# A change to a kernel

A Trainium2 kernel in raw Bass. Each change is traced through the code before it is run; then its result is given, and at the end why.

## The inputs

The reference program's inputs, by name, type and shape:

~~~text
x: float32 [6250, 256]
src: int32 [100000]
dst: int32 [100000]
edge_attr_128: float32 [100000, 128]
edge_attr_64: float32 [100000, 64]
L0_gnn_W1_l: float32 [256, 256]
L0_gnn_b1: float32 [256]
L0_gnn_W1_r: float32 [256, 256]
L0_gnn_W2_l: float32 [256, 256]
L0_gnn_b2: float32 [256]
L0_gnn_W2_r: float32 [256, 256]
L1_gnn_W1: float32 [320, 256]
L1_gnn_b1: float32 [256]
L1_gnn_W2: float32 [256, 256]
L1_gnn_b2: float32 [256]
L1_gnn_Wg: float32 [320, 256]
L1_gnn_bg: float32 [256]
L1_gnn_gamma: float32 [256]
L1_gnn_beta: float32 [256]
L2_gnn_W1: float32 [256, 128]
L2_gnn_b1: float32 [128]
L2_gnn_g1: float32 [128]
L2_gnn_be1: float32 [128]
L2_gnn_W2: float32 [128, 64]
L2_gnn_b2: float32 [64]
L2_gnn_g2: float32 [64]
L2_gnn_be2: float32 [64]
L2_gnn_Wfc: float32 [448, 256]
L2_gnn_bfc: float32 [256]
L3_gnn_Wn: float32 [256, 256]
L3_gnn_bn: float32 [256]
L3_gnn_We: float32 [256, 128]
L3_gnn_be: float32 [256]
L3_gnn_attn: float32 [1, 1, 256]
~~~

## The kernel

This version passes the check below. Parts that the changes do not touch are left out, as marked.

~~~python
import itertools
from contextlib import ExitStack
import concourse.bass as bass
from concourse import mybir
ALU = mybir.AluOpType
ACT = mybir.ActivationFunctionType
F32 = mybir.dt.float32
F32R = mybir.dt.float32r
I32 = mybir.dt.int32
AX_X = mybir.AxisListType.X
P = 128
QUAD = 4
# ... lines 13 to 18 left out
def ceil_div(a, b):
    return -(-a // b)
# ... lines 21 to 29 left out
    def sem(name):
        sems.append(nc.alloc_semaphore(name))
        return sems[-1]
# ... lines 33 to 38 left out
def hold(eng, held):
    eng.sem_inc(held, 1)
def chain(eng, sem, start=0):
    count = [0]
    def link(ins):
        count[0] += 1
        ins.then_inc(sem, 1)
        eng.wait_ge(sem, start + count[0])
# ... lines 47 to 49 left out
        sb, ps, sem = scope(nc, ctx)
# ... lines 51 to 75 left out
def step_tables(nc, k, src, dst, tiles_dram):
    T, C = k.T, k.NSTEP_PAD // P
    full = k.E // P
    whole = full // P
# ... lines 80 to 82 left out
    with ExitStack() as ctx:
        sb, ps, sem = scope(nc, ctx)
# ... lines 85 to 102 left out
        cleared, loaded, consts, counted, summed = (sem(n) for n in ("tab_cleared", "tab_loaded", "tab_consts", "tab_counted", "tab_summed"))
        placed, spread, rows_ready, rows_stored = (sem(n) for n in ("tab_placed", "tab_spread", "tab_rows_ready", "tab_rows_stored"))
        steps_ready, gathered, rel_ready, turned, link_s = (sem(n) for n in ("tab_steps_ready", "tab_gathered", "tab_rel_ready", "tab_turned", "tab_dve_chain"))
        block = ctx.enter_context(nc.Block())
        @block.sync
        def _(sp):
            sp.wait_ge(cleared, 1)
            for i, a in enumerate((dst, src)):
                sp.dma_start(raw[:, 0:whole, i, :], a[0:whole * P * P].rearrange("(c p l) -> p c l", p=P, l=P)).then_inc(loaded, 16)
                sp.dma_start(raw[0:some, whole, i, :], a[whole * P * P:full * P].rearrange("(p l) -> p l", l=P)).then_inc(loaded, 16)
                sp.dma_start(raw[some:some + 1, whole, i, :], a[k.E - P:k.E].unsqueeze(0)).then_inc(loaded, 16)
# ... lines 114 to 116 left out
        def _(pool):
# ... lines 118 to 127 left out
            for c in range(C):
                pool.indirect_dma_start(out=picked[:, c, :], out_offset=None, in_=tiles_dram,
                                        in_offset=bass.IndirectOffsetOnAxis(ap=t_of_i[:, c:c + 1], axis=0)).then_inc(gathered, 16)
        @block.vector
        def _(v):
# ... lines 133 to 137 left out
            link(v.tensor_tensor(dup[:, :], dup[:, :], dup2[:, :], ALU.mult))
# ... lines 139 to 143 left out
            v.tensor_tensor(rows[:, whole, 0, :], rows[:, whole, 0, :], dup[:, :], ALU.add).then_inc(rows_ready, 1)
# ... lines 145 to 154 left out
            v.scalar_tensor_tensor(cnt[:, :], cnt[:, :], 1.0, hi[:, :], ALU.add, ALU.mult).then_inc(counted, 1)
            v.wait_ge(counted, 1)
            v.wait_ge(summed, 1)
            link(v.tensor_copy(incl[:, :], p_small[:, 0:C]))
            link(v.tensor_tensor(start[:, :], cnt[:, :], incl[:, :], ALU.subtract))
            v.tensor_tensor(start[:, :], start[:, :], lo[:, :], ALU.add).then_inc(placed, 1)
# ... lines 161 to 163 left out
            for c in range(C):
                link(v.tensor_scalar(junk[:, :], incl_r[:, :], tile_no[:, c:c + 1], 0.0, ALU.is_le, ALU.add, accum_out=t_of[:, c:c + 1]))
            link(v.tensor_scalar(t_of[:, :], t_of[:, :], float(T - 1), None, ALU.min))
            for c in range(C):
                link(v.scalar_tensor_tensor(junk[:, :], all_no[:, :], t_of[:, c:c + 1], start_r[:, :], ALU.is_equal, ALU.mult, accum_out=b_of[:, c:c + 1]))
            v.tensor_copy(t_of_i[:, :], t_of[:, :]).then_inc(steps_ready, 1)
            link(v.tensor_tensor(b_of[:, :], b_of[:, :], tile_no[:, :], ALU.add))
            link(v.tensor_scalar(b128[:, :], b_of[:, :], float(P), None, ALU.mult))
            link(v.tensor_scalar(b_in[:, :], b_of[:, :], float(k.NB - 1), 0.0, ALU.min, ALU.max))
            link(v.tensor_scalar(base[:, :], t_of[:, :], float(P), float(k.E - P), ALU.mult, ALU.min))
            v.wait_ge(gathered, 16 * C)
# ... lines 175 to 184 left out
        def _(pe):
            pe.wait_ge(consts, 2)
            pe.wait_ge(counted, 1)
            for c in range(C):
                last = pe.matmul(p_small[:, c:c + 1], upto[:, :], cnt[:, c:c + 1], start=True, stop=(c == 0))
                for d in range(c):
                    last = pe.matmul(p_small[:, c:c + 1], k.ones[:, :], cnt[:, d:d + 1], start=False, stop=(d == c - 1))
            last.then_inc(summed, 1)
            def spread_rows(i, a):
                for c in range(C):
                    last = pe.matmul(p_rows[:, i, c * P:(c + 1) * P], a[:, c:c + 1].to_broadcast([P, P]), k.ident[:, :], start=True, stop=True)
                return last
# ... lines 197 to 200 left out
            for c in range(C):
                for i in range(2):
                    last = pe.transpose(p_rows[:, i, c * P:(c + 1) * P], picked[:, c, i * P:(i + 1) * P], k.ident[:, :])
            last.then_inc(turned, 1)
# ... lines 205 to 207 left out
def layer_norm_stats(nc, k, name, src_of, rstd, shift):
    with ExitStack() as ctx:
        sb, ps, sem = scope(nc, ctx)
        st = sb("st", [P, k.NB, 6])
        mean, half, var = sb("mean", [P, k.NB]), sb("half", [P, k.NB]), sb("var", [P, k.NB])
# ... lines 213 to 215 left out
        def _(v):
            link = chain(v, link_s)
            with v.Fori(0, k.NB // 2) as j:
# ... lines 219 to 221 left out
            link(v.tensor_tensor(mean[:, :], st[:, :, 1], st[:, :, 4], ALU.add))
            link(v.tensor_tensor(half[:, :], st[:, :, 1], st[:, :, 4], ALU.subtract))
            link(v.tensor_tensor(var[:, :], st[:, :, 2], st[:, :, 5], ALU.add))
            link(v.tensor_scalar(half[:, :], half[:, :], 0.5, None, ALU.mult))
            link(v.tensor_tensor(half[:, :], half[:, :], half[:, :], ALU.mult))
            link(v.tensor_scalar(var[:, :], var[:, :], 1.0 / k.D, EPS, ALU.mult, ALU.add))
            v.tensor_tensor(var[:, :], var[:, :], half[:, :], ALU.add).then_inc(var_ready, 1)
            v.wait_ge(std_ready, 1)
            link(v.reciprocal(rstd[:, :], var[:, :]))
            link(v.scalar_tensor_tensor(shift[:, :], mean[:, :], -0.5, rstd[:, :], ALU.mult, ALU.mult))
# ... lines 232 to 235 left out
def norm_relu(nc, k, name, table=None):
    with ExitStack() as ctx:
        sb, ps, sem = scope(nc, ctx)
# ... lines 239 to 241 left out
        with nc.Block() as block:
            @block.scalar
            def _(act):
                with act.Fori(0, k.NB // 2) as j:
                    for u in range(2):
                        b = 2 * j + u
                        act.activation(k.H[:, bass.ds(b, 1), 0:k.D], k.X[:, bass.ds(b, 1), :], ACT.Relu,
                                       bias=shift[:, bass.ds(b, 1)], scale=rstd[:, bass.ds(b, 1)]).then_inc(normed, 1)
                act.wait_ge(normed, k.NB)
            if table is not None:
                @block.gpsimd
                def _(pool):
                    pool.memset(k.H[:, :, k.D:k.D + 2], 1.0).then_inc(ones_set, 1)
                @block.sync
                def _(sp):
                    sp.wait_ge(normed, k.NB)
                    sp.wait_ge(ones_set, 1)
                    sp.dma_start(table.rearrange("(b p) w -> p b w", p=P), k.H[:, :, :]).then_inc(stored, 16)
                    sp.wait_ge(stored, 16)
def node_product(nc, k, name, loads, width, row, stage, finish):
    with ExitStack() as ctx:
        sb, ps, sem = scope(nc, ctx)
# ... lines 264 to 269 left out
        w_loaded = sem(f"{name}_w_loaded")
# ... lines 271 to 280 left out
        def stage_loop(eng, f):
            with eng.Fori(0, rounds) as j:
                for u in range(2):
                    eng.wait_ge(turned_p[u], j)
                    f(eng, inb[u], 2 * j + u).then_inc(staged[u], 1)
        def finish_one(eng, j, u):
            eng.wait_ge(product[u], j + 1)
            if extra:
                eng.wait_ge(stored[u], 16 * j)
            fin(eng, p_out[u], 2 * j + u, out_sb[u] if extra else None).then_inc(finished[u], 1)
        @block.sync
        def _(sp):
            for to, of in dmas:
                sp.dma_start(to, of).then_inc(w_loaded, 16)
            if extra:
                with sp.Fori(0, rounds) as j:
# ... lines 297 to 302 left out
        def _(pe):
            pe.wait_ge(w_loaded, 16 * len(dmas))
            with pe.Fori(0, rounds) as j:
                for u in range(2):
# ... lines 307 to 309 left out
                    for c, (K, _) in enumerate(weights):
                        last = pe.transpose(p_turn[u][0:K, c * P:(c + 1) * P], inb[u][:, at:at + K], k.ident[:, :])
                        at += K
                    last.then_inc(turned_p[u], 1)
                for u in range(2):
                    pe.wait_ge(copied[u], j + 1)
                    pe.wait_ge(finished[u], j)
                    for c, (K, w) in enumerate(weights):
                        last = pe.matmul(p_out[u][:, 0:width], turned[u][0:K, c * P:(c + 1) * P], w,
                                         start=(c == 0), stop=(c == chunks - 1 and bias is None))
                    if bias is not None:
                        last = pe.matmul(p_out[u][:, 0:width], k.ones[0:1, :], bias, start=False, stop=True)
                    last.then_inc(product[u], 1)
        Ks = [K for K, _ in weights]
        @block.scalar
        def _(act):
            with act.Fori(0, rounds) as j:
                for u in range(2):
                    act.wait_ge(turned_p[u], j + 1)
                    act.wait_ge(product[u], j)
                    n_full = sum(K == P for K in Ks)
                    last = act.copy(turned[u][:, 0:n_full * P], p_turn[u][:, 0:n_full * P])
                    for c, K in enumerate(Ks):
                        if K != P:
                            last = act.copy(turned[u][0:K, c * P:(c + 1) * P], p_turn[u][0:K, c * P:(c + 1) * P])
                    last.then_inc(copied[u], 1)
                if fin_engine == "scalar":
                    for u in range(2):
                        finish_one(act, j, u)
            if fin_engine == "scalar":
                for u in range(2):
                    act.wait_ge(finished[u], rounds)
        @block.gpsimd
        def _(pool):
            if "gpsimd" in stage:
                stage_loop(pool, stage["gpsimd"])
        @block.vector
        def _(v):
            with v.Fori(0, rounds) as j:
                if "vector" in stage:
                    for u in range(2):
                        v.wait_ge(turned_p[u], j)
                        stage["vector"](v, inb[u], 2 * j + u).then_inc(staged[u], 1)
                if fin_engine == "vector":
                    for u in range(2):
                        finish_one(v, j, u)
            if fin_engine == "vector":
                for u in range(2):
                    v.wait_ge(finished[u], rounds)
# ... lines 359 to 373 stand in the diff
    else:
        eng.wait_ge(used[q - back + Q], j + 1)
def index_feed(act, k, idx, index_ready, gathered, j, q, Q):
    if not_zero(j):
        act.wait_ge(gathered[q], 16 * QUAD * j)
    act.copy(idx[:, q * QUAD:(q + 1) * QUAD], k.srcS[:, bass.ds((j * Q + q) * QUAD, QUAD)]).then_inc(index_ready[q], 1)
def gather_quad(pool, k, table, G, idx, index_ready, rows_used, gathered, j, q, per=1):
    pool.wait_ge(index_ready[q], j + 1)
    pool.wait_ge(rows_used[q], per * (j + 1))
    hold(pool, k.held)
    for i in range(q * QUAD, (q + 1) * QUAD):
        pool.indirect_dma_start(out=G[:, i, :], out_offset=None, in_=table,
                                in_offset=bass.IndirectOffsetOnAxis(ap=idx[:, i:i + 1], axis=0)).then_inc(gathered[q], 16)
def pick_matrix(v, k, out, s, op=ALU.is_equal):
    return v.tensor_tensor(out, k.iota[:, :].unsqueeze(1).to_broadcast([P, QUAD, P]),
                           k.drelS[:, bass.ds(s, QUAD)].unsqueeze(2).to_broadcast([P, QUAD, P]), op)
def blocks_of(eng, k, s):
    _, values = k.nc.values_load_multi_w_load_instructions(
        k.blkT[0:1, bass.ds(s, QUAD)], engines=(eng.engine,), min_val=0, max_val=k.NB - 1,
        skip_runtime_bounds_check_because="step_tables clips the blocks to 0 .. NB - 1")
    return values
def load_attributes(sp, k, ea, ea_in, ea_loaded, j, q, Q):
    _, first_edges = k.nc.values_load_multi_w_load_instructions(
        k.baseT[0:1, bass.ds((j * Q + q) * QUAD, QUAD)], engines=(sp.engine,), min_val=0, max_val=k.E - P,
        skip_runtime_bounds_check_because="step_tables clips the tiles' first edges to 0 .. E - P")
    for r, at in enumerate(first_edges):
        sp.dma_start(ea_in[:, q * QUAD + r, :], ea[bass.ds(at, P), :]).then_inc(ea_loaded[q], 16)
def not_zero(n):
    return not isinstance(n, int) or n > 0
def sum_pass(nc, k, name, table, W, lo):
    Q = 4
    bodies = k.NSTEP // (Q * QUAD)
    with ExitStack() as ctx:
        sb, ps, sem = scope(nc, ctx)
        G = sb("G", [P, Q * QUAD, table.shape[1]])
        S = sb("S", [P, 2, QUAD, P])
        idx = sb("idx", [P, Q * QUAD], I32)
        psum = ps("p_sum", [P, 2, QUAD, 512])
        index_ready = [sem(f"{name}_index_ready{q}") for q in range(Q)]
        gathered = [sem(f"{name}_gathered{q}") for q in range(Q)]
        summed = [sem(f"{name}_summed{q}") for q in range(Q)]
        picks_ready, added = sem(f"{name}_picks_ready"), sem(f"{name}_added")
        block = ctx.enter_context(nc.Block())
        @block.scalar
        def _(act):
            for q in range(Q):
                index_feed(act, k, idx, index_ready, gathered, 0, q, Q)
            with act.Fori(0, bodies) as j:
                for q in range(Q):
                    index_feed(act, k, idx, index_ready, gathered, j + 1, q, Q)
        @block.gpsimd
        def _(pool):
            with pool.Fori(0, bodies) as j:
                for q in range(Q):
                    gather_quad(pool, k, table, G, idx, index_ready, summed, gathered, j, q)
        @block.tensor
        def _(pe):
            for s in summed:
                pe.sem_inc(s, 1)
            with pe.Fori(0, bodies) as j:
                for q in range(Q):
                    n = Q * j + q
                    pe.wait_ge(picks_ready, n + 1)
                    pe.wait_ge(gathered[q], 16 * QUAD * (j + 1))
                    pe.wait_ge(added, (n + 1) * QUAD)
                    for r in range(QUAD):
                        last = pe.matmul(psum[:, q % 2, r, 0:W], S[:, q % 2, r, :], G[:, q * QUAD + r, 0:W], start=True, stop=True)
                    last.then_inc(summed[q], 1)
        @block.vector
        def _(v):
            v.memset(k.AGG[:, :, lo:lo + W], 0.0).then_inc(added, 2 * QUAD)
            def step(quads):
                now, then = quads
                if then is not None:
                    j, q = then
                    wait_used(v, summed, j, q, Q, 2)
                    pick_matrix(v, k, S[:, q % 2, :, :], (Q * j + q) * QUAD).then_inc(picks_ready, 1)
                if now is not None:
                    j, q = now
                    n = Q * j + q
                    b = blocks_of(v, k, n * QUAD)
                    v.wait_ge(summed[q], j + 2)
                    for r in range(QUAD):
                        v.wait_ge(added, (n + 2) * QUAD + r)
                        v.tensor_tensor(rows_of(k.AGG, b[r], lo, lo + W), rows_of(k.AGG, b[r], lo, lo + W),
                                        psum[:, q % 2, r, 0:W], ALU.add).then_inc(added, 1)
            pipelined(v, bodies, Q, step, 1)
            v.wait_ge(added, 2 * QUAD + k.NSTEP)
# ... lines 462 to 468 stand in the diff
        S = sb("S", [P, QUAD, P])
        idx = sb("idx", [P, 2 * QUAD], I32)
        ea_in = sb("ea_in", [P, 2 * QUAD, A])
        parts = sb("parts", [P, QUAD, 2, A], F32R)
        partsT = sb("partsT", [P, QUAD * P], F32R)
        pre = sb("pre", [P, QUAD, 2 * D])
        gate = sb("gate", [P, 2, QUAD, D])
        coreT = sb("coreT", [P, 2, QUAD * P])
        msg = sb("msg", [P, QUAD, D])
        w_in = sb("w_in", [P, 2 * D])
        w_high, w_low = sb("w_high", [P, 2 * D], F32R), sb("w_low", [P, 2 * D], F32R)
        w2, ones2 = sb("w2", [P, 2, D]), sb("ones2", [2, P], F32R)
        b2_in, b2_high = sb("b2_in", [2, D]), sb("b2_high", [2, D], F32R)
        b2_parts = sb("b2_parts", [2, D], F32R)
        p_partsT = ps("p_partsT", [P, QUAD * P])
        p_pre = ps("p_pre", [P, 2, 2 * D])
# ... lines 485 to 645 stand in the diff
            v.tensor_copy(w_high[:, :], w_in[:, :]).then_inc(w_split, 1)
            v.tensor_copy(b2_high[:, :], b2_in[:, :]).then_inc(w_split, 1)
# ... lines 648 to 666 stand in the diff
    v.wait_ge(b2_chain, 1)
    v.tensor_scalar(b2_in[:, :], b2_in[:, :], k.ident[0:2, 1:2], None, ALU.mult).then_inc(b2_chain, 1)
    v.wait_ge(b2_chain, 2)
    v.scalar_tensor_tensor(b2_parts[:, :], b2_high[:, :].bitcast(F32), k.ident[0:2, 0:1], b2_in[:, :],
                           ALU.mult, ALU.add).then_inc(w_split, 1)
def attention_pass(nc, k, name, table, ea, v_row):
    D, A = k.D, ea.shape[1]
    W, Q = D + 1, 4
    bodies = k.NSTEP // (Q * QUAD)
    with ExitStack() as ctx:
        sb, ps, sem = scope(nc, ctx)
        G = sb("G", [P, Q * QUAD, D + 2])
        idx = sb("idx", [P, Q * QUAD], I32)
        ea_in = sb("ea_in", [P, Q * QUAD, A])
        masked = sb("masked", [P, 2, QUAD, P])
        weightT = sb("weightT", [P, 2, QUAD, P])
        weight = sb("weight", [P, 2, QUAD, P])
        minus_top = sb("minus_top", [P, k.NB])
        dot, logit = sb("dot", [P, 2, QUAD]), sb("logit", [P, 2, QUAD])
        step_top = sb("step_top", [P, 2, QUAD])
        minus, rise, scale = sb("minus", [P, 2, QUAD]), sb("rise", [P, 2, QUAD]), sb("scale", [P, 2, QUAD])
        p_turn = ps("p_turn", [P, 2, QUAD, P])
        p_back = ps("p_back", [P, 2, QUAD, P])
        p_sum = ps("p_sum", [P, QUAD, 512])
        index_ready = [sem(f"{name}_index_ready{q}") for q in range(Q)]
        gathered = [sem(f"{name}_gathered{q}") for q in range(Q)]
        ea_loaded = [sem(f"{name}_ea_loaded{q}") for q in range(Q)]
        logits_ready = [sem(f"{name}_logits_ready{q}") for q in range(Q)]
        summed = [sem(f"{name}_summed{q}") for q in range(Q)]
        masked_ready, turned, turned_back, weight_ready = (sem(f"{name}_{n}") for n in ("masked_ready", "turned", "turned_back", "weight_ready"))
        exp_ready, added = sem(f"{name}_exp_ready"), sem(f"{name}_added")
# ... lines 698 to 701 left out
        def _(sp):
            with sp.Fori(0, bodies) as j:
                for q in range(Q):
                    sp.wait_ge(logits_ready[q], j + 1)
                    load_attributes(sp, k, ea, ea_in, ea_loaded, j, q, Q)
            for q in range(Q):
                sp.wait_ge(ea_loaded[q], 16 * QUAD * bodies)
        @block.gpsimd
        def _(pool):
            with pool.Fori(0, bodies) as j:
                for q in range(Q):
                    gather_quad(pool, k, table, G, idx, index_ready, summed, gathered, j, q, QUAD)
        @block.tensor
        def _(pe):
            def turn(j, q):
# ... lines 717 to 719 left out
                for r in range(QUAD):
                    last = pe.transpose(p_turn[:, q % 2, r, :], masked[:, q % 2, r, :], k.ident[:, :])
                last.then_inc(turned, 1)
            def turn_back(j, q):
                n = Q * j + q
                pe.wait_ge(weight_ready, n + 1)
                for r in range(QUAD):
                    pe.wait_ge(exp_ready, (n + 2) * QUAD + r + 1)
                    last = pe.transpose(p_back[:, q % 2, r, :], weightT[:, q % 2, r, :], k.ident[:, :])
                last.then_inc(turned_back, 1)
            def sums(j, q):
                n = Q * j + q
                pe.wait_ge(weight_ready, n + 3)
                for r in range(QUAD):
                    pe.wait_ge(added, (n + 1) * QUAD + r + 1)
                    pe.matmul(p_sum[:, r, 0:W], weight[:, q % 2, r, :], G[:, q * QUAD + r, 0:W], start=True, stop=True).then_inc(summed[q], 1)
            def step(quads):
                now, then, later = quads
                if now is not None:
                    sums(*now)
                if later is not None:
                    turn(*later)
                if then is not None:
                    turn_back(*then)
            for s in summed:
                pe.sem_inc(s, QUAD)
            pe.sem_inc(turned, 2)
            pe.sem_inc(turned_back, 2)
            pipelined(pe, bodies, Q, step, 2)
        @block.scalar
        def _(act):
            def copy_weights(j, q):
                n = Q * j + q
                act.wait_ge(turned_back, n + 3)
                if q >= 2:
                    act.wait_ge(summed[q - 2], QUAD * (j + 2))
                else:
                    act.wait_ge(summed[q + 2], QUAD * (j + 1))
                act.copy(weight[:, q % 2, :, :], p_back[:, q % 2, :, :]).then_inc(weight_ready, 1)
            def mask(j, q):
                n = Q * j + q
                act.wait_ge(logits_ready[q], j + 2)
                for r in range(QUAD):
                    last = act.activation(masked[:, q % 2, r, :], masked[:, q % 2, r, :], ACT.Identity,
                                          bias=logit[:, q % 2, r:r + 1], scale=-BIG)
                last.then_inc(masked_ready, 1)
            def exps(j, q):
                n = Q * j + q
                act.wait_ge(tops_ready, n + 1)
                act.wait_ge(added, (n + 1) * QUAD)
# ... lines 770 to 774 left out
            def step(quads):
                now, then, later = quads
                if now is not None:
                    copy_weights(*now)
                    index_feed(act, k, idx, index_ready, gathered, now[0] + 1, now[1], Q)
                if later is not None:
                    mask(*later)
                if then is not None:
                    exps(*then)
            act.sem_inc(masked_ready, 2)
            act.sem_inc(weight_ready, 2)
            act.sem_inc(exp_ready, 2 * QUAD)
            for q in range(Q):
                index_feed(act, k, idx, index_ready, gathered, 0, q, Q)
            pipelined(act, bodies, Q, step, 2)
        @block.vector
        def _(v):
            for x in logits_ready:
                v.sem_inc(x, 1)
            v.memset(minus_top[:, :], -FLOOR).then_inc(top_set, 1)
            v.memset(k.AGG[:, :, 0:W], 0.0).then_inc(added, 2 * QUAD)
            def logits(j, q):
                n = Q * j + q
                v.wait_ge(gathered[q], 16 * QUAD * (j + 1))
                v.wait_ge(ea_loaded[q], 16 * QUAD * (j + 1))
                v.wait_ge(turned, n + 1)
                for r in range(QUAD):
                    i = q * QUAD + r
                    ins = v.tensor_tensor_reduce(ea_in[:, i, :], ea_in[:, i, :], v_row, 1.0, G[:, i, D + 1:D + 2],
                                                 ALU.mult, ALU.add, dot[:, q % 2, r:r + 1])
                ins.then_inc(dots_ready, 1)
                pick_matrix(v, k, masked[:, q % 2, :, :], n * QUAD, ALU.not_equal)
                v.wait_ge(dots_ready, n + 1)
                v.scalar_tensor_tensor(logit[:, q % 2, :], dot[:, q % 2, :], 0.01, dot[:, q % 2, :], ALU.mult, ALU.max).then_inc(logits_ready[q], 1)
# ... lines 809 to 812 left out
            def raise_top(j, q, r, b):
# ... lines 814 to 819 left out
                v.tensor_scalar(rise[:, q % 2, r:r + 1], step_top[:, q % 2, r:r + 1], top, 0.0, ALU.add, ALU.max)
                minus_ready = v.tensor_scalar(minus[:, q % 2, r:r + 1], step_top[:, q % 2, r:r + 1], -1.0, top, ALU.mult, ALU.min)
                if r == QUAD - 1:
                    minus_ready.then_inc(tops_ready, 1)
                v.tensor_scalar(top, step_top[:, q % 2, r:r + 1], -1.0, top, ALU.mult, ALU.min).then_inc(top_set, 1)
            def add(j, q, r, b):
# ... lines 826 to 828 left out
                v.wait_ge(summed[q], QUAD * (j + 1) + r + 1)
                v.wait_ge(added, (n + 2) * QUAD + r)
                v.scalar_tensor_tensor(rows_of(k.AGG, b, 0, W), rows_of(k.AGG, b, 0, W), scale[:, q % 2, r:r + 1],
                                       p_sum[:, r, 0:W], ALU.mult, ALU.add).then_inc(added, 1)
            def step(quads):
                now, then, later = quads
                if then is not None:
                    step_maxima(*then)
                if later is not None:
                    logits(*later)
                if then is not None:
                    b_then = blocks_of(v, k, (Q * then[0] + then[1]) * QUAD)
                if now is not None:
                    b_now = blocks_of(v, k, (Q * now[0] + now[1]) * QUAD)
                for r in range(QUAD):
                    if then is not None:
                        raise_top(*then, r, b_then[r])
                    if now is not None:
                        add(*now, r, b_now[r])
            pipelined(v, bodies, Q, step, 2)
            v.wait_ge(added, 2 * QUAD + k.NSTEP)
# ... lines 850 to 853 left out
def store_table(nc, k, name, table, of):
    with ExitStack() as ctx:
        sb, ps, sem = scope(nc, ctx)
        stored = sem(f"{name}_stored")
        with nc.Block() as block:
            @block.sync
            def _(sp):
                sp.dma_start(table.rearrange("(b p) w -> p b w", p=P), of).then_inc(stored, 16)
                sp.wait_ge(stored, 16)
def degrees(nc, k):
    with ExitStack() as ctx:
        sb, ps, sem = scope(nc, ctx)
        deg, plus = sb("deg", [P, k.NB]), sb("plus", [P, k.NB])
        link_s, plus_ready, root_ready = sem("deg_dve_chain"), sem("deg_plus_ready"), sem("deg_root_ready")
        with nc.Block() as block:
            @block.vector
            def _(v):
                link = chain(v, link_s)
                link(v.tensor_scalar(deg[:, :], k.AGG[:, :, k.D], 1.0, None, ALU.max))
                v.tensor_scalar(plus[:, :], k.AGG[:, :, k.D], 1.0, None, ALU.add).then_inc(plus_ready, 1)
# ... lines 874 to 880 left out
def gated_output(nc, k, gamma, beta):
    D = k.D
    with ExitStack() as ctx:
        sb, ps, sem = scope(nc, ctx)
# ... lines 885 to 887 left out
        layer_norm_stats(nc, k, "gout", lambda b: rows_of(k.H, b, 0, D), rstd, shift)
# ... lines 889 to 909 left out
def graph_norm(nc, k, name, lo, W, own, b, gain, beta):
    nbu, rest = k.NBU, k.N - (k.NBU - 1) * P
    Z, T = k.AGG[:, :, lo:lo + W], k.AGG[:, :, own:own + W]
    with ExitStack() as ctx:
        sb, ps, sem = scope(nc, ctx)
# ... lines 915 to 937 left out
        def _(v):
# ... lines 939 to 942 left out
            v.tensor_tensor(Z, Z, every_block(b_row[:, :], k.NB), ALU.add).then_inc(z_ready, 1)
# ... lines 944 to 946 left out
            v.tensor_tensor(T, Z, Z, ALU.mult).then_inc(sq_ready, 1)
            v.wait_ge(col_sums, 2)
            v.tensor_scalar(var[:, :], p_var[:, 0:W], 1.0 / k.N, EPS, ALU.mult, ALU.add).then_inc(var_ready, 1)
# ... lines 950 to 955 left out
def attention_constants(nc, k, attn, We, be, v_row, attn_row, const):
    D, A = We.shape
    with ExitStack() as ctx:
        sb, ps, sem = scope(nc, ctx)
# ... lines 960 to 973 left out
        def _(pe):
# ... lines 975 to 977 left out
            for c in range(D // P):
                last = pe.matmul(p_v[:, A:A + 1], a_col[:, c:c + 1].to_broadcast([P, P]), be_col[:, c:c + 1],
                                 start=(c == 0), stop=(c == D // P - 1))
            last.then_inc(made, 1)
# ... lines 982 to 987 left out
def attention_output(nc, k, out):
    D = k.D
    full, rest = k.N // P, k.N - k.N // P * P
    with ExitStack() as ctx:
        sb, ps, sem = scope(nc, ctx)
# ... lines 993 to 996 left out
        def _(v):
# ... lines 998 to 1001 left out
            v.scalar_tensor_tensor(k.X[:, :, :], k.AGG[:, :, 0:D], 0.0, k.X[:, :, :], ALU.max, ALU.add).then_inc(done, 1)
# ... lines 1003 to 1008 left out
def gnn(nc, x, src, dst, edge_attr_128, edge_attr_64,
# ... lines 1010 to 1015 left out
    k.N, k.D = x.shape
# ... lines 1017 to 1020 left out
    k.NSTEP = ceil_div(k.T + k.NBU - 1, 4 * QUAD) * 4 * QUAD
    k.NSTEP_PAD = ceil_div(k.NSTEP + 4 * QUAD, P) * P
    D, NB = k.D, k.NB
# ... lines 1024 to 1032 left out
        sb, ps, sem = scope(nc, ctx)
# ... lines 1034 to 1042 left out
        k.H = sb("H", [P, NB, D + 2])
# ... lines 1044 to 1122 left out
        sb_in, _, sem_in = scope(nc, inner)
# ... lines 1124 to 1146 left out
def turn_weights(nc, k, W, wT):
    n, m = W.shape
    with ExitStack() as ctx:
        sb, ps, sem = scope(nc, ctx)
# ... lines 1151 to 1158 left out
        def _(pe):
            pe.wait_ge(loaded, 16)
            for c in range(m // P):
                for a in range(n // P):
                    last = pe.transpose(p_w[:, c, a * P:(a + 1) * P], w_in[:, a, c * P:(c + 1) * P], k.ident[:, :])
            last.then_inc(turned, 1)
# ... lines 1165 to 1192 left out
~~~

## The check

Each version is built for the chip and then run in the instruction-level simulator with its race detector on. The run must end, and the outputs must be finite and agree with the reference within bounds. A version can fail by a data race, a semaphore race, a deadlock, NaN or inf, wrong values, a read of memory that it has not written, or a refusal by the build. The simulator fills memory that was never written with NaN and refuses most reads of bytes that still belong to an earlier tile.

## Change 1, to the kernel above

~~~diff
--- before.py
+++ after.py
@@ -359,15 +359,16 @@
 def rows_of(buf, b, lo, hi):
     return buf[:, bass.ds(b, 1), lo:hi].rearrange("p b d -> p (b d)")
 def after(j, q, Q, by=1):
-    return (j, q + by) if q + by < Q else (j + 1, q + by - Q)
+    return j + (q + by) // Q, (q + by) % Q
 def pipelined(eng, bodies, Q, step, depth):
     for lead in range(depth):
-        step([None] * (depth - lead) + [(0, i) for i in range(lead + 1)])
-    with eng.Fori(0, bodies - 1) as j:
+        step([None] * (depth - lead) + [after(0, i, Q, 0) for i in range(lead + 1)])
+    whole = bodies - ceil_div(depth, Q)
+    with eng.Fori(0, whole) as j:
         for q in range(Q):
-            step([(j, q)] + [after(j, q, Q, by) for by in range(1, depth + 1)])
-    for q in range(Q):
-        step([(bodies - 1, q + by) if q + by < Q else None for by in range(depth + 1)])
+            step([after(j, q, Q, by) for by in range(depth + 1)])
+    for n in range(whole * Q, bodies * Q):
+        step([after(0, n + by, Q, 0) if n + by < bodies * Q else None for by in range(depth + 1)])
 def wait_used(eng, used, j, q, Q, back):
     if q - back >= 0:
         eng.wait_ge(used[q - back], j + 2)
@@ -462,7 +463,8 @@
 def edge_mlp_pass(nc, k, name, table, ea, W1, Wg, W2, b2):
     D, A = k.D, ea.shape[1]
     assert 2 * A == P
-    bodies = k.NSTEP // (2 * QUAD)
+    Q = 2
+    bodies = k.NSTEP // (Q * QUAD)
     with ExitStack() as ctx:
         sb, ps, sem = scope(nc, ctx)
         G = sb("G", [P, 2 * QUAD, 2 * D])
@@ -485,161 +487,182 @@
         p_coreT = ps("p_coreT", [P, 2, QUAD * P])
         p_core = ps("p_core", [P, QUAD, D])
         p_sum = ps("p_sum", [P, 2, D])
-        two = range(2)
-        index_ready = [sem(f"{name}_index_ready{h}") for h in two]
-        gathered = [sem(f"{name}_gathered{h}") for h in two]
-        ea_loaded = [sem(f"{name}_ea_loaded{h}") for h in two]
-        pre_added = [sem(f"{name}_pre_added{h}") for h in two]
-        (w_loaded, w_split, high_ready, parts_ready, parts_turned, partsT_ready, pre_summed, pre_out, gate_out,
-         core_turned, coreT_ready, core_out, msg_ready, picks_ready, pair_summed, added, b2_chain) = (sem(f"{name}_{n}") for n in (
-             "w_loaded", "w_split", "high_ready", "parts_ready", "parts_turned", "partsT_ready", "pre_summed", "pre_out",
-             "gate_out", "core_turned", "coreT_ready", "core_out", "msg_ready", "picks_ready", "pair_summed", "added", "b2_chain"))
+        index_ready = [sem(f"{name}_index_ready{h}") for h in range(Q)]
+        gathered = [sem(f"{name}_gathered{h}") for h in range(Q)]
+        ea_loaded = [sem(f"{name}_ea_loaded{h}") for h in range(Q)]
+        high_ready, picks_ready, parts_ready, parts_turned, partsT_ready, gate_out, core_turned, coreT_ready = (
+            sem(f"{name}_{n}") for n in ("high_ready", "picks_ready", "parts_ready", "parts_turned", "partsT_ready", "gate_out",
+                                         "core_turned", "coreT_ready"))
+        pre_added = [sem(f"{name}_pre_added{h}") for h in range(Q)]
+        pre_summed, core_out, summed, added, msg_ready = (sem(f"{name}_{n}") for n in ("pre_summed", "core_out", "summed", "added", "msg_ready"))
+        w_loaded, w_split, b2_chain = (sem(f"{name}_{n}") for n in ("w_loaded", "w_split", "b2_chain"))
         block = ctx.enter_context(nc.Block())
         @block.sync
         def _(sp):
-            for half in two:
+            for half in range(2):
                 for i, w in enumerate((W1, Wg)):
                     sp.dma_start(w_in[half * A:(half + 1) * A, i * D:(i + 1) * D], w[D:D + A, :]).then_inc(w_loaded, 16)
             sp.dma_start(w2[:, :, :], W2.rearrange("(c p) n -> p c n", p=P)).then_inc(w_loaded, 16)
             sp.dma_start(b2_in[:, :], b2.partition_broadcast(2)).then_inc(w_loaded, 16)
             with sp.Fori(0, bodies) as j:
-                for h in two:
-                    sp.wait_ge(parts_ready, 2 * j + h + 1)
-                    load_attributes(sp, k, ea, ea_in, ea_loaded, j, h, 2)
-            for h in two:
+                for h in range(Q):
+                    sp.wait_ge(parts_ready, Q * j + h + 1)
+                    load_attributes(sp, k, ea, ea_in, ea_loaded, j, h, Q)
+            for h in range(Q):
                 sp.wait_ge(ea_loaded[h], 16 * QUAD * bodies)
         @block.gpsimd
         def _(pool):
             with pool.Fori(0, bodies) as j:
-                for h in two:
-                    gather_quad(pool, k, table, G, idx, index_ready, pre_added, gathered, j, h)
+                for h in range(Q):
+                    gather_quad(pool, k, table, G, idx, index_ready, pre_added, gathered, j, h, QUAD)
         @block.tensor
         def _(pe):
-            def core_gate(j, h):
-                n = 2 * j + h
+            def turn_parts(j, h):
+                n = Q * j + h
                 pe.wait_ge(parts_ready, n + 3)
-                if not_zero(n):
-                    pe.wait_ge(partsT_ready, n)
+                pe.wait_ge(partsT_ready, n + 1)
                 for r in range(QUAD):
                     last = pe.transpose(p_partsT[:, r * P:(r + 1) * P], parts[:, r, :, :].rearrange("p a b -> p (a b)").bitcast(F32), k.ident[:, :])
                 last.then_inc(parts_turned, 1)
-                pe.wait_ge(partsT_ready, n + 1)
-                for r in range(QUAD):
-                    pe.wait_ge(pre_out, 2 + QUAD * n + r - 1)
-                    pe.matmul(p_pre[:, r % 2, :], partsT[:, r * P:(r + 1) * P], w_high[:, :], start=True, stop=False)
-                    pe.matmul(p_pre[:, r % 2, :], partsT[:, r * P:(r + 1) * P], w_low[:, :], start=False, stop=True).then_inc(pre_summed, 1)
+            def core_gate(j, h, r):
+                if r == 0:
+                    pe.wait_ge(partsT_ready, Q * j + h + 2)
+                if r >= 2:
+                    pe.wait_ge(pre_added[h], QUAD * (j + 1) + r - 1)
+                elif h == 1:
+                    pe.wait_ge(pre_added[0], QUAD * (j + 1) + r + 3)
+                else:
+                    pe.wait_ge(pre_added[1], QUAD * j + r + 3)
+                pe.matmul(p_pre[:, r % 2, :], partsT[:, r * P:(r + 1) * P], w_high[:, :], start=True, stop=False)
+                pe.matmul(p_pre[:, r % 2, :], partsT[:, r * P:(r + 1) * P], w_low[:, :], start=False, stop=True).then_inc(pre_summed, 1)
             def turn_core(j, h):
-                n = 2 * j + h
-                pe.wait_ge(pre_added[h], j + 2)
-                if not_zero(n):
-                    pe.wait_ge(coreT_ready, n)
+                n = Q * j + h
+                pe.wait_ge(pre_added[h], QUAD * (j + 2))
+                pe.wait_ge(coreT_ready, n + 1)
                 for f in range(2):
                     for r in range(QUAD):
                         last = pe.transpose(p_coreT[:, f, r * P:(r + 1) * P], pre[:, r, f * P:(f + 1) * P], k.ident[:, :])
                 last.then_inc(core_turned, 1)
             def core_product(j, h):
-                n = 2 * j + h
-                pe.wait_ge(coreT_ready, n + 1)
-                pe.wait_ge(msg_ready, n + 1)
+                n = Q * j + h
+                pe.wait_ge(coreT_ready, n + 2)
+                pe.wait_ge(msg_ready, 2 * n + 4)
                 for r in range(QUAD):
                     for f in range(2):
                         pe.matmul(p_core[:, r, :], coreT[:, f, r * P:(r + 1) * P], w2[:, f, :], start=(f == 0), stop=False)
-                    last = pe.matmul(p_core[:, r, :], ones2[:, :], b2_parts[:, :], start=False, stop=True)
-                last.then_inc(core_out, 1)
-            def sums(j, h):
-                n = 2 * j + h
-                pe.wait_ge(msg_ready, n + 2)
-                pe.wait_ge(picks_ready, n + 1)
-                for q in range(2):
-                    pe.wait_ge(added, n * QUAD + 2 * q + 2)
-                    for r in (2 * q, 2 * q + 1):
-                        last = pe.matmul(p_sum[:, r % 2, :], S[:, r, :], msg[:, r, :], start=True, stop=True)
-                    last.then_inc(pair_summed, 1)
+                    pe.matmul(p_core[:, r, :], ones2[:, :], b2_parts[:, :], start=False, stop=True).then_inc(core_out, 1)
+            def sums(j, h, pair):
+                n = Q * j + h
+                if pair == 0:
+                    pe.wait_ge(picks_ready, n + 1)
+                pe.wait_ge(msg_ready, 2 * n + 5 + pair)
+                pe.wait_ge(added, n * QUAD + 2 * pair + 2)
+                for r in (2 * pair, 2 * pair + 1):
+                    last = pe.matmul(p_sum[:, r % 2, :], S[:, r, :], msg[:, r, :], start=True, stop=True)
+                last.then_inc(summed, 2)
+            def step(quads):
+                past, now, then, later = quads
+                for pair in range(2):
+                    if past is not None:
+                        sums(*past, pair)
+                    if then is not None:
+                        core_gate(*then, 2 * pair)
+                        core_gate(*then, 2 * pair + 1)
+                if later is not None:
+                    turn_parts(*later)
+                if now is not None:
+                    core_product(*now)
+                if then is not None:
+                    turn_core(*then)
+            for x in (parts_turned, core_turned):
+                pe.sem_inc(x, 1)
+            for x in (pre_summed, core_out, summed):
+                pe.sem_inc(x, QUAD)
             pe.wait_ge(w_split, 5)
-            core_gate(0, 0)
-            turn_core(0, 0)
-            def step(now, then):
-                core_gate(*then)
-                core_product(*now)
-                turn_core(*then)
-                sums(*now)
-            with pe.Fori(0, bodies - 1) as j:
-                step((j, 0), (j, 1))
-                step((j, 1), (j + 1, 0))
-            step((bodies - 1, 0), (bodies - 1, 1))
-            core_product(bodies - 1, 1)
-            sums(bodies - 1, 1)
+            pipelined(pe, bodies, Q, step, 3)
         @block.scalar
         def _(act):
             def split_high(j, h):
-                n = 2 * j + h
                 act.wait_ge(ea_loaded[h], 16 * QUAD * (j + 1))
-                if not_zero(n):
-                    act.wait_ge(parts_turned, n)
+                act.wait_ge(parts_turned, Q * j + h + 1)
                 act.copy(parts[:, :, 0, :], ea_in[:, h * QUAD:(h + 1) * QUAD, :]).then_inc(high_ready, 1)
-            def body(j, h, last=False):
-                n = 2 * j + h
-                act.wait_ge(parts_turned, n + 1)
-                act.wait_ge(pre_summed, QUAD * n) if not_zero(n) else None
+            def copy_parts(j, h):
+                n = Q * j + h
+                act.wait_ge(parts_turned, n + 2)
+                act.wait_ge(pre_summed, QUAD * (n + 1))
                 act.copy(partsT[:, :], p_partsT[:, :]).then_inc(partsT_ready, 1)
-                if not last:
-                    split_high(*((j, 1) if h == 0 else (j + 1, 0)))
-                act.wait_ge(pre_added[h], j + 2)
-                act.wait_ge(msg_ready, n) if not_zero(n) else None
+            def gates(j, h):
+                act.wait_ge(pre_added[h], QUAD * (j + 2))
+                act.wait_ge(msg_ready, 2 * (Q * j + h) + 2)
                 act.activation(gate[:, h, :, :], pre[:, :, D:2 * D], ACT.Sigmoid).then_inc(gate_out, 1)
-                index_feed(act, k, idx, index_ready, gathered, j + 1, h, 2)
-                act.wait_ge(core_turned, n + 1)
-                act.wait_ge(core_out, n) if not_zero(n) else None
+            def relu_core(j, h):
+                n = Q * j + h
+                act.wait_ge(core_turned, n + 2)
+                act.wait_ge(core_out, QUAD * (n + 1))
                 act.activation(coreT[:, 0, :], p_coreT[:, 0, :], ACT.Relu)
                 act.activation(coreT[:, 1, :], p_coreT[:, 1, :], ACT.Relu).then_inc(coreT_ready, 1)
-            for h in two:
-                index_feed(act, k, idx, index_ready, gathered, 0, h, 2)
-            split_high(0, 0)
-            body(0, 0)
-            body(0, 1)
-            with act.Fori(1, bodies - 1) as j:
-                body(j, 0)
-                body(j, 1)
-            body(bodies - 1, 0)
-            body(bodies - 1, 1, last=True)
+            def step(quads):
+                now, then, later = quads
+                if then is not None:
+                    copy_parts(*then)
+                if later is not None:
+                    split_high(*later)
+                if now is not None:
+                    gates(*now)
+                    index_feed(act, k, idx, index_ready, gathered, now[0] + 1, now[1], Q)
+                    relu_core(*now)
+            for x in (partsT_ready, gate_out, coreT_ready):
+                act.sem_inc(x, 1)
+            for h in range(Q):
+                index_feed(act, k, idx, index_ready, gathered, 0, h, Q)
+            pipelined(act, bodies, Q, step, 2)
         @block.vector
         def _(v):
             def split_low(j, h):
-                n = 2 * j + h
-                v.wait_ge(high_ready, n + 1)
+                v.wait_ge(high_ready, Q * j + h + 1)
                 v.wait_ge(ea_loaded[h], 16 * QUAD * (j + 1))
                 v.tensor_tensor(parts[:, :, 1, :], ea_in[:, h * QUAD:(h + 1) * QUAD, :], parts[:, :, 0, :].bitcast(F32), ALU.subtract).then_inc(parts_ready, 1)
-            def add_rows(j, h):
-                n = 2 * j + h
-                v.wait_ge(gathered[h], 16 * QUAD * (j + 1))
-                if not_zero(n):
-                    v.wait_ge(core_turned, n)
-                    v.wait_ge(gate_out, n)
+            def add_rows(j, h, r):
+                n = Q * j + h
+                if r == 0:
+                    v.wait_ge(gathered[h], 16 * QUAD * (j + 1))
+                    v.wait_ge(core_turned, n + 1)
+                    v.wait_ge(gate_out, n + 1)
+                v.wait_ge(pre_summed, QUAD * (n + 1) + r + 1)
+                v.tensor_tensor(pre[:, r, :], p_pre[:, r % 2, :], G[:, h * QUAD + r, :], ALU.add).then_inc(pre_added[h], 1)
+            def accumulate(j, h, r, b):
+                s = (Q * j + h) * QUAD + r
+                if r % 2 == 0:
+                    v.wait_ge(summed, s + QUAD + 2)
+                v.wait_ge(added, s + 2)
+                v.tensor_tensor(rows_of(k.H, b, 0, D), rows_of(k.H, b, 0, D), p_sum[:, r % 2, :], ALU.add).then_inc(added, 1)
+            def messages(j, h):
+                n = Q * j + h
+                v.wait_ge(gate_out, n + 2)
+                for r in (0, 2):
+                    v.wait_ge(core_out, QUAD * (n + 1) + r + 2)
+                    v.tensor_tensor(msg[:, r:r + 2, :], p_core[:, r:r + 2, :], gate[:, h, r:r + 2, :], ALU.mult).then_inc(msg_ready, 1)
+            def step(quads):
+                past, now, then, _, last = quads
+                if past is not None:
+                    b = blocks_of(v, k, (Q * past[0] + past[1]) * QUAD)
                 for r in range(QUAD):
-                    v.wait_ge(pre_summed, QUAD * n + r + 1)
-                    v.tensor_tensor(pre[:, r, :], p_pre[:, r % 2, :], G[:, h * QUAD + r, :], ALU.add).then_inc(pre_out, 1)
-                v.wait_ge(pre_out, 2 + QUAD * n + QUAD)
-                v.sem_inc(pre_added[h], 1)
-            def messages(j, h):
-                n = 2 * j + h
-                if not_zero(n):
-                    v.wait_ge(pair_summed, 2 * n)
-                pick_matrix(v, k, S[:, :, :], j * 2 * QUAD + h * QUAD).then_inc(picks_ready, 1)
-                b = blocks_of(v, k, j * 2 * QUAD + h * QUAD)
-                v.wait_ge(core_out, n + 1)
-                v.wait_ge(gate_out, n + 1)
-                v.tensor_tensor(msg[:, 0:2, :], p_core[:, 0:2, :], gate[:, h, 0:2, :], ALU.mult)
-                v.tensor_tensor(msg[:, 2:4, :], p_core[:, 2:4, :], gate[:, h, 2:4, :], ALU.mult).then_inc(msg_ready, 1)
-                for r in range(QUAD):
-                    if r % 2 == 0:
-                        v.wait_ge(pair_summed, 2 * n + r // 2 + 1)
-                    v.wait_ge(added, 2 + n * QUAD + r)
-                    v.tensor_tensor(rows_of(k.H, b[r], 0, D), rows_of(k.H, b[r], 0, D), p_sum[:, r % 2, :],
-                                    ALU.add).then_inc(added, 1)
-            for x in (*pre_added, msg_ready):
-                v.sem_inc(x, 1)
+                    if past is not None:
+                        accumulate(*past, r, b[r])
+                    if then is not None:
+                        add_rows(*then, r)
+                if now is not None:
+                    n = Q * now[0] + now[1]
+                    v.wait_ge(summed, QUAD * (n + 1))
+                    pick_matrix(v, k, S[:, :, :], n * QUAD).then_inc(picks_ready, 1)
+                if last is not None:
+                    split_low(*last)
+                if now is not None:
+                    messages(*now)
+            for x in pre_added:
+                v.sem_inc(x, QUAD)
+            v.sem_inc(msg_ready, 4)
             v.sem_inc(added, 2)
-            v.sem_inc(pre_out, 2)
             v.sem_inc(parts_ready, 2)
             v.wait_ge(w_loaded, 96)
             v.memset(ones2[:, :].bitcast(F32), 1.0).then_inc(w_split, 1)
@@ -648,19 +671,7 @@
             v.wait_ge(w_split, 3)
             v.tensor_tensor(w_low[:, :], w_in[:, :], w_high[:, :].bitcast(F32), ALU.subtract).then_inc(w_split, 1)
             b2_split(v, k, b2_in, b2_high, b2_parts, b2_chain, w_split)
-            split_low(0, 0)
-            add_rows(0, 0)
-            split_low(0, 1)
-            add_rows(0, 1)
-            messages(0, 0)
-            with v.Fori(0, bodies - 1) as j:
-                split_low(j + 1, 0)
-                add_rows(j + 1, 0)
-                messages(j, 1)
-                split_low(j + 1, 1)
-                add_rows(j + 1, 1)
-                messages(j + 1, 0)
-            messages(bodies - 1, 1)
+            pipelined(v, bodies, Q, step, 4)
             v.wait_ge(added, 2 + k.NSTEP)
 def b2_split(v, k, b2_in, b2_high, b2_parts, b2_chain, w_split):
     v.tensor_tensor(b2_in[:, :], b2_in[:, :], b2_high[:, :].bitcast(F32), ALU.subtract).then_inc(b2_chain, 1)
~~~

### Trace

**Step 1. The diff in order.**
- `after` becomes divmod arithmetic. `pipelined` gets `whole = bodies - ceil_div(depth, Q)` and a flat tail; it is used by `sum_pass`, `attention_pass` and now `edge_mlp_pass`.
- `edge_mlp_pass` names `Q = 2`.
- The semaphores change: `pre_out` and `pair_summed` go, and `summed` comes. `pre_added[h]` counts rows, `core_out` rows, `msg_ready` halves.
- SP and Pool: the same loads, with gathers now using `per=QUAD`.
- PE: `turn_parts`, `core_gate` by row, `turn_core`, `core_product`, `sums` by pair, depth 3. PSUM buffers are `p_partsT`, `p_pre`, `p_coreT`, `p_core`, `p_sum`.
- ACT: `copy_parts`, `split_high`, `gates`, `relu_core`, depth 2.
- DVE: `accumulate`, `add_rows`, `pick_matrix`, `split_low`, `messages`, depth 4.
- The hand-written DVE prologue is replaced by `pipelined(v, bodies, Q, step, 4)`.

**Step 2. Does the driver visit each quad once?** For depth 4 and Q=2, lead 0 gives `[None]*4 + [(0,0)]`, and lead 3 gives `[None, (0,0), (0,1), (1,0), (1,1)]`. The loop runs bodies-2 trips; its last step has n = 2*bodies-5, whose furthest member is 2*bodies-1, the last quad. The tail covers n = 2*bodies-4 to 2*bodies-1 with None past the end. Depth 3 also has `whole = bodies - 2`; depth 2 has bodies-1. For Q=4 with depth 1 or 2, `whole` is bodies-1 as before. NSTEP is a multiple of 16, so bodies is at least 2 here. Every sequence is complete.

**Step 3. Initial values.** PE sets `parts_turned`, `core_turned` to 1 and `pre_summed`, `core_out`, `summed` to 4. ACT sets `partsT_ready`, `gate_out`, `coreT_ready` to 1. DVE sets `pre_added` to 4, `msg_ready` to 4, `added` and `parts_ready` to 2. Each semaphore has one incrementing engine, so no two engines' increments can meet one wait.

**Step 4. parts and partsT.** `split_high(n)` waits `parts_turned >= n+1`, which means turns 0..n-1 are complete. `split_low(n)` waits `high_ready >= n+1`, inheriting that. `turn_parts(n)` waits `parts_ready >= n+3`: 2 plus n+1 splits. Its bank is free by `partsT_ready >= n+1`, meaning n copies. `copy_parts(n)` waits turn n (`n + 2`) and `pre_summed >= 4(n+1)`, all products of quads below n. For n=0 these are 2 and 4. The SP load of quad 2 waits `parts_ready >= 3`, which is split 0, the last reader of that `ea_in` half. This part is ordered.

**Step 5. Can `core_gate` overwrite an unread `p_pre` bank?** Row r overwrites the row two back.
- Quad (0,0), r=0,1: `pre_added[1] >= 3, 4`, met by the initial 4, with nothing to protect.
- Quad (0,0), r=2: `pre_added[0] >= 5`, row 0 read. r=3: 6, row 1 read.
- Quad (0,1), r=0: `pre_added[0] >= 7`, row 2 of quad 0 read. r=1: 8, row 3 read.
- Quad (5,0), r=0: `pre_added[1] >= 23`; quad (4,1) row 2 brings 4+16+3 = 23.

Each row of 2D = 512 floats is one bank, given D = 256 from the two P-wide halves in `turn_core`. DVE reads row r after `pre_summed >= 4(n+1)+r+1`, exactly that row's increment. The writing and reading banks never coincide unordered.

**Step 6. pre, G and gate.** `add_rows(n,0)` waits `core_turned >= n+1` and `gate_out >= n+1`, both readers of `pre` for n-1. `turn_core` and `gates` wait `QUAD*(j+2)`, all four rows. Pool waits `4(j+1)` on `pre_added[h]`: for j=1 that is 8, quad (0,h) fully added, so its G slots are free. `gates(n)` overwrites `gate[:, h]`, used by n-2. It waits `msg_ready >= 2n+2`: 4+2(n-1) is the value after messages 0..n-2, which equals it. Two gate buffers suffice.

**Step 7. p_coreT, coreT, p_core.** `turn_core(n)` waits `coreT_ready >= n+1`, ReLU n-1 done. `relu_core(n)` waits `core_turned >= n+2` and `core_out >= 4(n+1)`, products of n-1 done. `core_product(n)` waits `coreT_ready >= n+2` and `msg_ready >= 2n+4`, messages n-1 complete. `p_core` puts rows 0,1 in one bank and rows 2,3 in the next. Message half r=0 waits `core_out >= 4(n+1)+2`, by which both rows of the first bank are finished, while PE writes the second bank. The PSUM page of the Trainium skill makes any same-bank overlap of two engines in one quadrant an error; this half-by-half release follows the bank boundary. It also says a start clears bits over the bank. Row 1's start comes after row 0's group has ended, so no open sum is lost.

**Step 8. p_sum is one bank, so does any sum overlap a read?** `sums(n,pair)` waits `added >= 4n+2*pair+2`. For n=0: 2, then 4 (accumulates 0 and 1 complete). For n=3, pair 1: 16, from 2+12+2. `accumulate(n,r)` for even r waits `summed >= 4n+r+6`: for n=0, 6 and 8, the values after pairs 0 and 1. Odd rows share the preceding wait. `added >= s+2` means every previous update of `k.H` has completed, so repeated blocks are safe.

**Step 9. S and msg.** `pick_matrix` for n follows `summed >= 4(n+1)`, all sums of n-1 complete, and `messages(n)` follows it on DVE, so `msg` is free as well. PE waits `picks_ready >= n+1` and `msg_ready >= 2n+5+pair`, the right half each time.

**Step 10. Does the new interleaving hang?** Take step m on every engine. DVE `accumulate(m,0)` needs PE `sums(m,0)`, which needs messages m from DVE step m-1. DVE `add_rows(m+2,0)` needs `core_turned` from PE step m-1, gates m+1 from ACT step m+1, and `core_gate(m+2,0)` from PE step m. That ACT step needs `turn_parts(m+2)` and core gates m+1, both PE step m-1. Accumulates 0,1 release `sums(m,1)`, and row adds 0,1 release core gates 2,3, in the same alternating order on both engines.

The furthest reach is DVE `split_low(m+4)` before `messages(m+1)`. It needs ACT step m+2, where `copy_parts(m+3)` precedes `split_high(m+4)`. This copy needs `turn_parts(m+3)`, which PE step m issues right after the core gates and before `core_product(m+1)`. That turn needs `split_low(m+3)`, from DVE step m-1. ACT step m+1 must end first: its ReLU needs `turn_core(m+1)` and `core_product(m)`, both PE step m-1. No cycle remains. The gather for m+2 needs the index copied in ACT step m and adds of m, both earlier.

**Step 11. Ends.** At the start, DVE split 0 needs ACT's first lead only. Split 1 needs `copy_parts(0)`, fed by PE's first lead `turn_parts(0)`. PE first waits `w_split >= 5`, raised by DVE before its pipeline. Split 2 follows the adds of quad 0, which feed core gates 2,3. At the end DVE waits `2 + k.NSTEP`, exactly all accumulates. The final index feed reads into the padding of NSTEP_PAD as the feed range requires.

**Step 12. Legality and names.** No new operand kind or tensor shape appears, `two` is gone with its users, and the block registers `b` number four. The helper `scope` is left out, but the semaphore count does not grow.

**Step 13. Weighing.** No failing wait was found. The riskiest access is PE writing `p_sum` in pair 1 beside DVE's reads of the same bank; `pe.wait_ge(added, n * QUAD + 2 * pair + 2)` closes it. The longest dependency, split four quads ahead, also resolves. The forecast is a pass.

Verdict before the run: it passes the check (chance of passing: 90 in 100).

### Result

The version passed the check.

## Why change 1 passed

A near version failed with a data race:

~~~text
PsumBankConflict: PSUM bank conflict (core 0): DVE READ(p_sum_15) and the earlier PE WRITE(p_sum_15) both use PSUM bank 7, partitions 0-31, and nothing orders them: the earlier instruction is PE instruction #2946 and engine DVE is only synchronized with PE instructions through #2943.
Prior Instruction I-2881 :  PE Matmult wait:S[mlp_added]>=R[PE_tmp_2878] out=[dt.float32@p_sum_15_set+256:[[512, 128], [1, 256]]] in=[dt.float32@msg_15_set+256:[[1024, 128], [1, 256]], dt.float32@S_15_set+128:[[512, 128], [1, 128]]] start_tensor_calc=True stop_tensor_calc=True tile_size=(128, 128) tile_position=(0, 0)  update:S[mlp_summed]++1
[cut]
~~~

From that version to this one (the hunks that bear on the fault; one other is left out):

~~~diff
--- before.py
+++ after.py
@@ -552,18 +552,21 @@
                         pe.matmul(p_core[:, r, :], coreT[:, f, r * P:(r + 1) * P], w2[:, f, :], start=(f == 0), stop=False)
                     pe.matmul(p_core[:, r, :], ones2[:, :], b2_parts[:, :], start=False, stop=True).then_inc(core_out, 1)
-            def sums(j, h, r):
+            def sums(j, h, pair):
                 n = Q * j + h
-                if r == 0:
+                if pair == 0:
                     pe.wait_ge(picks_ready, n + 1)
-                pe.wait_ge(msg_ready, 2 * n + 5 + r // 2)
-                pe.wait_ge(added, n * QUAD + r + 1)
-                pe.matmul(p_sum[:, r % 2, :], S[:, r, :], msg[:, r, :], start=True, stop=True).then_inc(summed, 1)
+                pe.wait_ge(msg_ready, 2 * n + 5 + pair)
+                pe.wait_ge(added, n * QUAD + 2 * pair + 2)
+                for r in (2 * pair, 2 * pair + 1):
+                    last = pe.matmul(p_sum[:, r % 2, :], S[:, r, :], msg[:, r, :], start=True, stop=True)
+                last.then_inc(summed, 2)
             def step(quads):
                 past, now, then, later = quads
-                for r in range(QUAD):
+                for pair in range(2):
+                    if past is not None:
+                        sums(*past, pair)
                     if then is not None:
-                        core_gate(*then, r)
-                    if past is not None:
-                        sums(*past, r)
+                        core_gate(*then, 2 * pair)
+                        core_gate(*then, 2 * pair + 1)
                 if later is not None:
                     turn_parts(*later)
@@ -630,5 +633,6 @@
             def accumulate(j, h, r, b):
                 s = (Q * j + h) * QUAD + r
-                v.wait_ge(summed, s + QUAD + 1)
+                if r % 2 == 0:
+                    v.wait_ge(summed, s + QUAD + 2)
                 v.wait_ge(added, s + 2)
                 v.tensor_tensor(rows_of(k.H, b, 0, D), rows_of(k.H, b, 0, D), p_sum[:, r % 2, :], ALU.add).then_inc(added, 1)
~~~

The easiest place to break was `p_sum`. Its two D-wide rows, 256 floats each, together fill one 2 KiB bank, so writing one row while the other is read conflicts even though the bytes differ. The skill's PSUM page states that bank rule, and the message reports a breach of it.

In this version `sums` waits `added >= n * QUAD + 2 * pair + 2`, so both reads of the previous pair have ended. It then writes both rows, and only `last.then_inc(summed, 2)` releases them. DVE's even row waits `s + QUAD + 2`, the value after the whole pair.

In the near version row r waited `n * QUAD + r + 1`. For r = 1 that is 4n + 2, a value `added` already holds before row 0 of quad n is accumulated. DVE's row 0 waited only `s + QUAD + 1`, the first matmul's count. The message prints a PE write at `p_sum_15_set+256` from `S_15_set+128`, which is row 1, so the DVE read is likely row 0's accumulate.

DVE was synchronized through #2943 against the write #2946. That gap fits one `sums` matmul followed by the two of a `core_gate`, then the next `sums` (likely).

The trace in hindsight. The forecast was right. Step 8 decided it: it treats `p_sum` as one bank and gives `added` waits of 2, then 4 for quad 0, 16 for quad 3 pair 1, and `summed` waits of 6 and 8; all recount correctly. Step 5's 5, 6, 7, 8 and 23 and step 6's `msg_ready` value 2n+2 also recount.

Step 10's no-cycle argument was a hand trace, and the pass settles it for the simulator. Step 12 leaned on the left-out `scope`, and step 11's padding read on the left-out size of `k.srcS`; the pass settles both for this build. Timing on a chip was not run.

To carry over. When a PSUM tile's two halves share one bank and its handoff between PE and DVE is regrouped, check that each engine's wait covers every access of the other engine to the bank, not only to its own half.
